# A change to a kernel

A Trainium2 kernel in raw Bass. Each change is traced through the code before it is run; then its result is given, and at the end why.

## The inputs

The reference program's inputs, by name, type and shape:

~~~text
x: float32 [32, 128, 128]
cond_1024: float32 [32, 128]
L0_cond_Wx: float32 [128, 512]
L0_cond_Wh: float32 [128, 512]
L0_cond_b: float32 [512]
L0_ffn_norm_weight: float32 [128]
L0_ffn_router_w: float32 [8, 128]
L0_ffn_sw1: float32 [128, 512]
L0_ffn_sb1: float32 [512]
L0_ffn_sw2: float32 [512, 128]
L0_ffn_sb2: float32 [128]
L0_ffn_ew1: float32 [8, 128, 512]
L0_ffn_eb1: float32 [8, 512]
L0_ffn_ew2: float32 [8, 512, 128]
L0_ffn_eb2: float32 [8, 128]
~~~

## The kernel

This version passes the check below. Parts that the changes do not touch are left out, as marked.

~~~python
import concourse.bass as bass
from concourse import mybir
# ... lines 3 to 8 stand in the diff
ACT = mybir.ActivationFunctionType
AX = mybir.AxisListType
N = 32
T = 128
D = 128
HID = 512
E = 8
X = E + 1
KT = HID // 128
GATES = 4
GS = 128 // N
STEPS = 16
TOK = STEPS * N
NG = STEPS // GS
CHUNKS = T // STEPS
TILES = X * KT
LEAD = 4
LAG = 3
ZB = 3
# ... lines 28 to 41 stand in the diff
class Segment:
    def __init__(self, ffn, lstm, base, start=LEAD, lead=LEAD, last=False, has_final=True):
        self.ffn, self.lstm, self.base = ffn, lstm, base
        self.first, self.last, self.tail = ffn is None, last, lstm is None
        self.has_final = has_final
        self.start, self.end = start, STEPS + lead
        self.before = STEPS + start
        self.steps = range(start, self.end)
# ... lines 50 to 67 stand in the diff
        n = self.end - self.start
        return range(TILES * (l - self.start) // n, TILES * (l - self.start + 1) // n)
    def first_layer(self, l):
        return list(range(LAG if l == self.start and self.ffn is not None else 0)) + [
            j + LAG for j in self.tiles_at(l) if j + LAG < TILES]
    def held_back(self, l):
# ... lines 74 to 94 stand in the diff
        def sb(name, shape, dt=F32):
            return ctx.enter_context(nc.sbuf_tensor(name, shape, dt))
        def ps(name):
# ... lines 98 to 111 stand in the diff
        b_round = sb("b_round", [64, D], F32R)
        b_parts = sb("b_parts", [64, D], F32R)
        gate_mask = sb("gate_mask", [64, GATES, 128])
        gate_maskr = sb("gate_maskr", [64, GATES, 128], F32R)
        gates = [sb(f"gates{s}", [128, GATES + 1, N]) for s in range(2)]
        uv = sb("uv", [128, 2, N])
        tanh_c = sb("tanh_c", [128, N])
        o_scaled = sb("o_scaled", [128, N])
        hs = sb("hs", [128, (STEPS + LEAD) * N])
        h_a, h_b = sb("h_a", [128, (STEPS + LEAD) * N], F16), sb("h_b", [128, (STEPS + LEAD) * N], F16)
        rw_parts = sb("rw_parts", [128, 3, E], BF16)
        rw_rest = sb("rw_rest", [128, 2, E])
# ... lines 124 to 129 stand in the diff
        ident, ones = sb("ident", [128, 128]), sb("ones", [128, 1])
        before = sb("before", [128, E, E])
        minus_half = sb("minus_half", [128, NG])
        stats = sb("stats", [128, NG, 1 + 3 * E])
        raw_logits = sb("raw_logits", [128, NG, E])
        var, rms = sb("var", [128, NG]), sb("rms", [128, NG])
        logits, probs = sb("logits", [128, NG, E]), sb("probs", [128, NG, E])
        above, equal = sb("above", [128, NG, E, E]), sb("equal", [128, NG, E, E])
        rank, chosen = sb("rank", [128, NG, E]), sb("chosen", [128, NG, E])
        total, total_inv = sb("total", [128, NG]), sb("total_inv", [128, NG])
        comb = sb("comb", [128, E, NG])
        comb_rows = sb("comb_rows", [E * NG, 128])
        comb_bc = sb("comb_bc", [128, E, TOK])
        xn = sb("xn", [128, TOK])
        xn_hi, xn_lo = sb("xn_hi", [128, TOK], F32R), sb("xn_lo", [128, TOK], F32R)
        w_raw = [sb(f"w_raw{x_}", [128, 2, HID]) for x_ in range(WRING)]
        w_hi = sb("w_hi", [128, X, 2, HID], F32R)
        w_lo = sb("w_lo", [128, X, 2, HID], F32R)
        h_full = [sb(f"h_full{s}", [128, TOK]) for s in range(RING)]
        h_hi = [sb(f"h_hi{s}", [128, TOK], F32R) for s in range(RING)]
# ... lines 150 to 155 stand in the diff
        spare_ps = ps("spare_ps")
        s_consts = sem("consts")
# ... lines 158 to 170 stand in the diff
        s_gates = sem("gates_summed")
        s_gates_act = sem("gates_tanh")
        s_uv = sem("uv_done")
        s_c = sem("cell_done")
        s_tanh_c = sem("tanh_c_done")
# ... lines 176 to 178 left out
        s_wh = sem("wh_split")
# ... lines 180 to 187 left out
        s_wt = sem("weighted_done")
        s_acc = sem("acc_done")
# ... lines 190 to 197 left out
        s_xhi = sem("xn_hi_done")
        s_xlo = sem("xn_lo_done")
        s_comb = sem("comb_done")
        s_masked = sem("ties_masked")
# ... lines 202 to 209 stand in the diff
        early = Segment(0, 1, len(intro.spare), start=FIRST_LEAD, has_final=False)
        loop_base = early.base + len(early.spare)
        loop_uses = len(Segment(1, 2, 0).spare)
        LOOP_END = CHUNKS - 2
        def looped(i):
            return Segment(i, i + 1, (i - 1) * loop_uses + loop_base)
        late = Segment(CHUNKS - 2, CHUNKS - 1, loop_base + (LOOP_END - 1) * loop_uses, last=True)
        outro = Segment(CHUNKS - 1, None, late.base + len(late.spare))
        FINAL_USE = outro.base + len(outro.spare)
        def run(eng, segment):
            segment(intro)
            segment(early)
            with eng.Fori(1, LOOP_END) as i:
                segment(looped(i))
# ... lines 224 to 250 stand in the diff
                sp.dma_start(w_raw[n % WRING][:, 1, :].rearrange("p (j o) -> p j o", j=KT),
                             w2.rearrange("(j p) o -> p j o", p=128)).then_inc(s_w[n], 16)
# ... lines 253 to 267 stand in the diff
                        for half in range(2):
                            wait(sp, s_wt, g.ffn * X - (0 if half else E // 2))
# ... lines 270 to 287 stand in the diff
            def ordered(ins):
                count[0] += 1
                ins.then_inc(s_const_step, 1)
                pool.wait_ge(s_const_step, count[0])
            nc.gpsimd.memset(b_rows[:, :], 0.0).then_inc(s_zeroed, 1)
            ordered(nc.gpsimd.memset(ident[:, :], 0.0))
            nc.gpsimd.affine_select(out=ident[:, :], in_=ident[:, :], compare_op=ALU.not_equal, fill=1.0, base=0,
                                    pattern=[[-1, 128]], channel_multiplier=1).then_inc(s_consts, 1)
            ordered(nc.gpsimd.memset(gate_mask[:, :, :], 0.0))
            ordered(nc.gpsimd.memset(b_scale[:, :], 0.5))
            for r in (0, 32):
                ordered(nc.gpsimd.affine_select(out=gate_mask[:, :, :], in_=gate_mask[:, :, :], compare_op=ALU.not_equal,
                                                fill=1.0, base=-r, pattern=[[-1, GATES], [0, 128]], channel_multiplier=1))
                ordered(nc.gpsimd.affine_select(out=b_scale[:, :], in_=b_scale[:, :], compare_op=ALU.not_equal,
                                                fill=1.0, base=-(r + GATES - 1), pattern=[[0, 1]], channel_multiplier=1))
            ordered(nc.gpsimd.memset(gates[0][:, GATES, :], 0.0))
            nc.gpsimd.memset(ones[:, :], 1.0).then_inc(s_consts, 1)
            ordered(nc.gpsimd.memset(before[:, :, :], 1.0))
            ordered(nc.gpsimd.affine_select(out=before[:, :, :], in_=before[:, :, :], compare_op=ALU.is_gt,
                                            fill=0.0, base=0, pattern=[[1, E], [-1, E]], channel_multiplier=0))
            nc.gpsimd.memset(minus_half[:, :], -0.5).then_inc(s_consts, 1)
            pool.wait_ge(s_consts, 3)
            def segment(g):
                for l in g.steps:
                    if l == g.stats_at:
                        pool.wait_ge(s_var, g.lstm + 1)
                        nc.gpsimd.tensor_tensor(rms[:, :], var[:, :], minus_half[:, :], ALU.pow).then_inc(s_rms, 1)
                        pool.wait_ge(s_rms, g.lstm + 1)
# ... lines 316 to 346 stand in the diff
                    act.wait_ge(s_copied, g.lstm)
                cols = slice(k * 128, (k + 1) * 128)
                nc.scalar.activation(h_sq[:, cols], hs[:, cols], ACT.Square).then_inc(s_sq, 1)
            def relu(g, j):
                J = g.ffn * TILES + j
                act.wait_ge(s_z, J + 1)
                wait(act, s_l2, J - RING + 1)
                bias = params[:, ROW_B1 + j:ROW_B1 + j + 1]
                if j % 2 == 0:
                    nc.scalar.activation(h_hi[j % RING][:, :], z_ps[j % ZB][:, :], ACT.Relu, bias=bias)
                nc.scalar.activation(h_full[j % RING][:, :], z_ps[j % ZB][:, :], ACT.Relu, bias=bias).then_inc(s_hf, 1)
            def segment(g):
                for l in g.steps:
                    if g.has_step(l):
                        s = g.step(l)
# ... lines 362 to 371 stand in the diff
                        nc.scalar.activation(tanh_c[:, :], gates[(l + 1) % 2][:, GATES, :], ACT.Tanh, scale=0.5).then_inc(s_tanh_c, 1)
                    if g.first and l < 2 * X:
                        n, w = l // 2, l % 2
# ... lines 375 to 422 stand in the diff
                if j % 2:
                    nc.vector.tensor_copy(h_hi[j % RING][:, :], h_full[j % RING][:, :]).then_inc(s_hi, 1)
                    dve.wait_ge(s_hi, g.ffn * (TILES // 2) + j // 2 + 1)
                nc.vector.tensor_tensor(h_lo[j % RING][:, :], h_full[j % RING][:, :],
                                        h_hi[j % RING][:, :].bitcast(F32), ALU.subtract).then_inc(s_lo, 1)
            def weigh(g, n):
                dve.wait_ge(s_l2, g.ffn * TILES + (n + 1) * KT)
                b2 = params[:, ROW_B2 + n:ROW_B2 + n + 1]
                if n == 0:
                    nc.vector.tensor_scalar(acc[:, :], eo_ps[0][:, :], b2, None, ALU.add).then_inc(s_wt, 1)
                else:
                    dve.wait_ge(s_bc[(n - 1) // (E // 2)], (g.ffn + 1) * 16)
                    wait(dve, s_acc, g.ffn * E + n - 2)
                    nc.vector.scalar_tensor_tensor(weighted[n % 2][:, :], eo_ps[n % 2][:, :], b2, comb_bc[:, n - 1, :],
# ... lines 437 to 445 stand in the diff
                dve.wait_ge(s_spare_read, g.use("scale") + 1)
                wait(dve, s_z, c * TILES)
                nc.vector.tensor_copy(xn_hi[:, :], xn[:, :]).then_inc(s_xhi, 1)
                dve.wait_ge(s_xhi, c + 1)
                nc.vector.tensor_tensor(xn_lo[:, :], xn[:, :], xn_hi[:, :].bitcast(F32), ALU.subtract).then_inc(s_xlo, 1)
            def compare(g):
                dve.wait_ge(s_probs, g.lstm + 1)
                other = probs[:, :, :].unsqueeze(2).broadcast_to([128, NG, E, E])
                own = probs[:, :, :].unsqueeze(3).broadcast_to([128, NG, E, E])
                nc.vector.tensor_tensor(above[:, :, :, :], other, own, ALU.is_gt).then_inc(s_route, 1)
                nc.vector.tensor_tensor(equal[:, :, :, :], other, own, ALU.is_equal).then_inc(s_route, 1)
            def choose(c):
                n = [2]
                def ordered(ins):
                    n[0] += 1
                    ins.then_inc(s_route, 1)
                    dve.wait_ge(s_route, c * ROUTE + n[0])
                dve.wait_ge(s_masked, (c + 1) * 2)
                ordered(nc.vector.tensor_reduce(rank[:, :, :], above[:, :, :, :], AX.X, ALU.add))
                ordered(nc.vector.scalar_tensor_tensor(chosen[:, :, :], rank[:, :, :], 1.5, probs[:, :, :], ALU.is_lt, ALU.mult))
                ordered(nc.vector.tensor_reduce(total[:, :], chosen[:, :, :], AX.X, ALU.add))
                ordered(nc.vector.tensor_scalar(total_inv[:, :], total[:, :], EPS_TOP, None, ALU.add))
                ordered(nc.vector.reciprocal(total[:, :], total_inv[:, :]))
                nc.vector.tensor_tensor(comb[:, :, :].rearrange("p e g -> p g e"), chosen[:, :, :],
                                        total[:, :].unsqueeze(2).broadcast_to([128, NG, E]), ALU.mult).then_inc(s_comb, 1)
                assert n[0] == ROUTE
            def segment(g):
                for l in g.steps:
                    if g.has_step(l):
                        s, now, nxt = g.step(l), gates[l % 2], gates[(l + 1) % 2]
                        dve.wait_ge(s_gates_act, s + 1)
                        wait(dve, s_c, s)
                        nc.vector.scalar_tensor_tensor(uv[:, :, :], now[:, 0:2, :], 1.0, now[:, 3:5, :], ALU.add, ALU.mult).then_inc(s_uv, 1)
                        dve.wait_ge(s_uv, s + 1)
                        nc.vector.scalar_tensor_tensor(nxt[:, GATES, :], uv[:, 1, :], 0.5, uv[:, 0, :], ALU.mult, ALU.add).then_inc(s_c, 1)
                        nc.vector.tensor_scalar(o_scaled[:, :], now[:, 2, :], 1.0, H_SCALE / 2, ALU.add, ALU.mult).then_inc(s_o, 1)
                    for j in g.held_back(l - 1):
                        split(g, j)
                    if g.has_step(l):
                        dve.wait_ge(s_tanh_c, s + 1)
                        dve.wait_ge(s_o, s + 1)
                        cols = slice(l * N, (l + 1) * N)
                        nc.vector.tensor_tensor(h_a[:, cols], o_scaled[:, :], tanh_c[:, :], ALU.mult).then_inc(s_ha, 1)
                        nc.vector.tensor_tensor(hs[:, cols], o_scaled[:, :], tanh_c[:, :], ALU.mult).then_inc(s_hs, 1)
# ... lines 490 to 497 stand in the diff
                        dve.wait_ge(s_spare_read, g.use("stats") + 1)
                        nc.vector.tensor_scalar(var[:, :], stats[:, :, 0], 1.0 / (D * H_SCALE * H_SCALE), EPS_RMS, ALU.mult, ALU.add).then_inc(s_var, 1)
                        nc.vector.tensor_reduce(raw_logits[:, :, :], stats[:, :, 1:].rearrange("p g (k e) -> p g e k", k=3),
                                                AX.X, ALU.add).then_inc(s_raw, 1)
# ... lines 502 to 509 stand in the diff
                        nc.vector.tensor_tensor(w_lo[:, n, w, :], w_raw[n % WRING][:, w, :], w_hi[:, n, w, :].bitcast(F32), ALU.subtract).then_inc(s_w_split, 1)
                    for j in g.taken_on(l):
                        split(g, j)
                    if l == g.scale_at:
                        split_xn(g)
                    if l == g.end - 1 and g.has_step(l):
                        lead = (g.end - STEPS) * N
                        dve.wait_ge(s_h, g.step(l) + 1)
                        for state in (h_a, h_b, hs):
                            last = nc.vector.tensor_copy(state[:, 0:lead], state[:, TOK:TOK + lead])
                        last.then_inc(s_copied, 1)
                    if l == g.start and g.ffn is not None:
                        choose(g.ffn)
# ... lines 523 to 548 stand in the diff
                bank = gate_ps[(l // GS) % 2]
                if g.first and l == 0:
                    for k in range(GATES):
                        c0 = k * 128
                        last = nc.tensor.matmul(bank[:, c0:c0 + N], wh[:, k * D:(k + 1) * D], h_init[:, :], start=False, stop=False,
                                                skip_group_check=True)
# ... lines 555 to 565 stand in the diff
                            if h is h_b and k == 0 and w == 0:
                                wait(pe, s_h, s)
                            last = nc.tensor.matmul(bank[:, c0:c0 + N], wh_parts[:, w, k * D:(k + 1) * D], h[:, cols], start=False,
                                                    stop=(l % GS == GS - 1), skip_group_check=True)
                last.then_inc(s_gates, 1)
            def layer1(g, j):
# ... lines 572 to 575 left out
                wait(pe, s_hf, J - ZB + 1)
# ... lines 577 to 582 left out
            def layer2(g, j):
# ... lines 584 to 586 left out
                if k == 0:
                    wait(pe, s_wt, g.ffn * X + (n - 1 if n else 0))
# ... lines 589 to 594 left out
            def broadcast_columns(src):
                for k in range(NG):
                    last = nc.tensor.transpose(spare_ps[:, k * 128:(k + 1) * 128], src(k).broadcast_to([128, 128]), ident[:, :])
                last.then_inc(s_spare, 1)
# ... lines 599 to 631 stand in the diff
                            nc.tensor.matmul(spare_ps[:, c0:c0 + 1], h_sq[:, cols], ones[:, :], start=True, stop=True)
                            parts = rw_parts[:, :, :].rearrange("p k e -> p (k e)")
                            nc.tensor.matmul(spare_ps[:, c0 + 1:c0 + 1 + 3 * E], h_a[:, cols], parts, start=True, stop=False)
                            last = nc.tensor.matmul(spare_ps[:, c0 + 1:c0 + 1 + 3 * E], h_b[:, cols], parts, start=False, stop=True)
                        last.then_inc(s_spare, 1)
                    if l == g.scale_at:
# ... lines 638 to 644 stand in the diff
                            layer1(g, j)
                    for j in g.tiles_at(l):
                        if j + LAG < TILES:
                            layer1(g, j + LAG)
                        layer2(g, j)
                    if l == g.start + 1 and g.ffn is not None:
                        pe.wait_ge(s_comb, g.ffn + 1)
                        to_spare(g.use("comb"))
                        nc.tensor.transpose(spare_ps[0:E * NG, 0:128], comb[:, :, :].rearrange("p e g -> p (e g)"), ident[:, :]).then_inc(s_spare, 1)
            run(pe, segment)
            final(CHUNKS - 1, FINAL_USE)
_INS = ['x', 'cond_1024', 'L0_cond_Wx', 'L0_cond_Wh', 'L0_cond_b', 'L0_ffn_norm_weight', 'L0_ffn_router_w', 'L0_ffn_sw1',
        'L0_ffn_sb1', 'L0_ffn_sw2', 'L0_ffn_sb2', 'L0_ffn_ew1', 'L0_ffn_eb1', 'L0_ffn_ew2', 'L0_ffn_eb2']
_OUTS = [((N, T, D), 'float32')]
def kernel(**inputs):
# ... lines 660 to 665 left out
    for name in _INS:
        a = _np.ascontiguousarray(inputs[name])
        arrays[f"in_{name}_dram"] = a
        args.append(nc.dram_tensor(f"in_{name}_dram", a.shape, _mybir.dt.from_np(a.dtype), kind="ExternalInput").ap())
    for i, (shape, dtype) in enumerate(_OUTS):
        dt = _mybir.dt.from_np(_np.dtype(dtype))
        args.append(nc.dram_tensor(f"out_{i}_dram", shape, dt, kind="ExternalOutput").ap())
# ... lines 673 to 675 left out
~~~

## The check

Each version is built for the chip and then run in the instruction-level simulator with its race detector on. The run must end, and the outputs must be finite and agree with the reference within bounds. A version can fail by a data race, a semaphore race, a deadlock, NaN or inf, wrong values, a read of memory that it has not written, or a refusal by the build. The simulator fills memory that was never written with NaN and refuses most reads of bytes that still belong to an earlier tile. The race detector takes semaphore waits and drains, with what follows from them, as order. Queue order serves between TensorE's matmuls and transposes, except in the row-tile case below; on another engine it does not order a compute instruction's write after an earlier compute instruction's read, whatever the distance. It also counts as data races, when nothing orders them, two engines on one PSUM bank and 32-partition quadrant, reads included; two matmuls from different row tiles of one tiling mode into one bank and quadrant; and two Pool instructions in which different Q7 cores both read or both write the same 16 partitions, the cores being counted from each operand's start partition. A wait on an engine's compute instruction covers its earlier compute instructions. Most reads of SBUF or PSUM bytes last written under another tensor's name are refused, padding included.

## Change 1, to the kernel above

~~~diff
--- before.py
+++ after.py
@@ -3,6 +3,7 @@
 from contextlib import ExitStack
 F32 = mybir.dt.float32
 F32R = mybir.dt.float32r
+I32 = mybir.dt.int32
 BF16 = mybir.dt.bfloat16
 F16 = mybir.dt.float16
 ALU = mybir.AluOpType
@@ -28,14 +29,15 @@
 WRING = 5
 RING = 6
 H_SCALE = 2.0 ** 12
+WH_SCALE = 2.0 ** 14
+WH_LEAST = 2.0 ** -40
 EPS_RMS = 1e-8
 EPS_TOP = 1e-6
 ROW_B1 = 0
 ROW_B2 = ROW_B1 + TILES
 ROW_NW = ROW_B2 + X
 ROW_RW = ROW_NW + 1
-ROW_H0 = ROW_RW + E
-ROWS = ROW_H0 + N
+ROWS = ROW_RW + E
 def wait(eng, sem, value):
     if not isinstance(value, int) or value > 0:
         eng.wait_ge(sem, value)
@@ -50,18 +52,18 @@
         self.stats_at, self.scale_at = (None, None) if self.tail else (self.end - lead // 2 - 1, self.end - lead // 2)
         self.spare = []
         if self.first:
-            self.spare += [("params", 0), ("xt", 0)]
+            self.spare += ["wh_max", "x_first", "h0", "params"]
         for l in self.steps:
             if self.transposes_x(l):
-                self.spare.append(("xt", l // GS + 1))
+                self.spare.append("x_next")
             if l == self.stats_at:
-                self.spare.append(("stats", 0))
+                self.spare.append("stats")
             if l == self.scale_at:
-                self.spare.append(("scale", 0))
-            if l == start + 1 and has_final:
-                self.spare.append(("final", 0))
+                self.spare.append("scale")
+            if l == start + 2 and has_final:
+                self.spare.append("final")
             if l == start + 1 and ffn is not None:
-                self.spare.append(("comb", 0))
+                self.spare.append("comb")
     def tiles_at(self, l):
         if self.ffn is None or l < self.start:
             return range(0)
@@ -74,21 +76,26 @@
         return [j for j in self.first_layer(l)[-1:] if j < TILES - 1]
     def taken_on(self, l):
         return [j for j in self.first_layer(l) if j not in self.held_back(l)]
+    def opening(self, l):
+        return [0] if l == self.start and self.ffn is not None else []
     def weighed_at(self, l):
         return [j // KT - 1 for j in self.tiles_at(l) if j >= KT and j % KT == 1] + [X - 1] * (
             l == self.end - 1 and self.ffn is not None)
+    def compares_at(self, l):
+        return not self.tail and l == self.end - 1
     def has_step(self, l):
         return not self.tail and not (self.last and l >= STEPS)
     def transposes_x(self, l):
-        return not self.tail and l % GS == 0 and not (self.last and l // GS + 1 >= NG)
+        return not self.tail and not self.last and l == STEPS - GS
     def primes(self, l):
-        return not self.tail and l % GS == 2 and not (self.last and l // GS + 1 >= NG)
-    def use(self, name, k=0):
-        return self.base + self.spare.index((name, k))
+        k = l // GS + 1
+        if self.tail or (self.last and k >= NG) or l % GS not in (1, 2):
+            return None
+        return k, range(0, 2) if l % GS == 1 else range(2, GATES)
+    def use(self, name):
+        return self.base + self.spare.index(name)
     def step(self, l):
         return self.lstm * STEPS + l
-    def group(self, l):
-        return self.lstm * NG + l // GS
 def adaln_ffn_kernel(nc, x, cond, Wx, Wh, b, nw, rw, sw1, sb1, sw2, sb2, ew1, eb1, ew2, eb2, out):
     ctx = ExitStack()
     with ctx:
@@ -98,14 +105,17 @@
             return ctx.enter_context(nc.psum_tensor(name, [128, 512], F32))
         def sem(name):
             return ctx.enter_context(nc.semaphore(name))
-        x_group = [sb(f"x_group{s}", [128, D]) for s in range(2)]
-        x_t = sb("x_t", [D, 128])
-        x_res = sb("x_res", [128, NG, D])
-        out_sb = sb("out_sb", [128, NG, D])
+        x_chunk = sb("x_chunk", [128, GS, D])
+        x_t = sb("x_t", [D, TOK])
+        x_res = sb("x_res", [128, GS, D])
+        out_sb = sb("out_sb", [128, GS, D])
         wx_raw, wh_raw = sb("wx_raw", [D, GATES * D]), sb("wh_raw", [D, GATES * D])
         wx, wh = sb("wx", [D, GATES * D]), sb("wh", [D, GATES * D])
-        wh_parts = sb("wh_parts", [D, 3, GATES * D], BF16)
-        wh_rest = sb("wh_rest", [D, 2, GATES * D])
+        wh_parts = sb("wh_parts", [D, 2, GATES * D], F16)
+        row_max, wh_max = sb("row_max", [D, 1]), sb("wh_max", [D, 1])
+        wh_top = sb("wh_top", [D, 1])
+        wh_top_inv = sb("wh_top_inv", [D, 1])
+        unit = sb("unit", [D, 5])
         b_rows = sb("b_rows", [64, D])
         b_scale = sb("b_scale", [64, 1])
         b_scaled = sb("b_scaled", [64, D])
@@ -124,6 +134,7 @@
         h_sq = sb("h_sq", [128, TOK])
         params_in = sb("params_in", [ROWS, D])
         params = sb("params", [D, ROWS])
+        h0_in = sb("h0_in", [N, D])
         h_init = sb("h_init", [128, N])
         nw_scaled = sb("nw_scaled", [128, 1])
         rw_scaled = sb("rw_scaled", [128, E])
@@ -150,6 +161,7 @@
         h_lo = [sb(f"h_lo{s}", [128, TOK], F32R) for s in range(RING)]
         weighted = [sb(f"weighted{s}", [128, TOK]) for s in range(2)]
         acc = sb("acc", [128, TOK])
+        summed = sb("summed", [128, TOK])
         gate_ps = [ps(f"gate_ps{s}") for s in range(2)]
         z_ps = [ps(f"z_ps{s}") for s in range(ZB)]
         eo_ps = [ps(f"eo_ps{s}") for s in range(2)]
@@ -158,13 +170,17 @@
         s_zeroed = sem("b_rows_zeroed")
         s_const_step = sem("const_step")
         s_params_in = sem("params_in_dma")
-        s_wlstm = sem("lstm_weights_dma")
+        s_wx_in, s_wh_in = sem("wx_dma"), sem("wh_dma")
         s_brow = sem("b_rows_dma")
         s_w = [sem(f"w_dma{x_}") for x_ in range(X)]
-        s_x = [sem(f"x_group_dma{s}") for s in range(2)]
+        s_x = sem("x_chunk_dma")
+        s_h0 = sem("h0_dma")
         s_res = sem("x_res_dma")
         s_out = sem("out_dma")
-        s_setup = sem("setup_dve")
+        s_setup = sem("bias_split")
+        s_params = sem("params_done")
+        s_row_max = sem("row_max_done")
+        s_unit = sem("unit_done")
         s_wx = sem("wx_scaled")
         s_spare = sem("spare_written")
         s_spare_read = sem("spare_read")
@@ -202,8 +218,11 @@
         s_row = sem("comb_rows_dma")
         s_bc = [sem(f"comb_bc_dma{s}") for s in range(2)]
         ROUTE = 7
-        SETUP = 6
-        SPLIT3 = 5
+        UNITS = 9
+        UNIT_WH, UNIT_WH_HALF, UNIT_WX, UNIT_WX_HALF, UNIT_TANH = range(5)
+        BIAS_STEPS = 3
+        WH_STEPS = 3
+        PARAM_STEPS = 7
         block = ctx.enter_context(nc.Block())
         FIRST_LEAD = 2
         intro = Segment(None, 0, 0, start=0, lead=FIRST_LEAD, has_final=False)
@@ -224,27 +243,23 @@
             segment(late)
             segment(outro)
         comb_dram = nc.dram_tensor("comb_scratch", (CHUNKS, E * TOK), F32, kind="Internal").ap()
-        x_by_group = x.rearrange("n (q t) d -> q t n d", t=GS)
-        x_by_chunk = x.rearrange("n (c g t) d -> c t n g d", g=NG, t=GS)
-        out_by_chunk = out.rearrange("n (c g t) d -> c t n g d", g=NG, t=GS)
+        x_by_chunk = x.rearrange("n (c g t) d -> c n g (t d)", g=NG, t=GS)
+        out_by_chunk = out.rearrange("n (c g t) d -> c n g (t d)", g=NG, t=GS)
         @block.sync
         def _(sp):
-            def load_group(q, slot):
-                for t in range(GS):
-                    sp.dma_start(x_group[slot][t * N:(t + 1) * N, :], x_by_group[q, t]).then_inc(s_x[slot], 16)
+            def load_x(c):
+                sp.dma_start(x_chunk[:, :, :].rearrange("p t d -> p (t d)"), x_by_chunk[c]).then_inc(s_x, 16)
             def load_residual(c):
-                for t in range(GS):
-                    sp.dma_start(x_res[t * N:(t + 1) * N, :, :], x_by_chunk[c, t]).then_inc(s_res, 16)
+                sp.dma_start(x_res[:, :, :].rearrange("p t d -> p (t d)"), x_by_chunk[c]).then_inc(s_res, 16)
             def store(c):
-                for t in range(GS):
-                    sp.dma_start(out_by_chunk[c, t], out_sb[t * N:(t + 1) * N, :, :]).then_inc(s_out, 16)
+                sp.dma_start(out_by_chunk[c], out_sb[:, :, :].rearrange("p t d -> p (t d)")).then_inc(s_out, 16)
             rows = [(ROW_B1, sb1.rearrange("(j p) -> j p", p=128)), (ROW_B1 + KT, eb1.rearrange("e (j p) -> (e j) p", p=128)),
                     (ROW_B2, sb2.rearrange("(a p) -> a p", a=1)), (ROW_B2 + 1, eb2),
-                    (ROW_NW, nw.rearrange("(a p) -> a p", a=1)), (ROW_RW, rw), (ROW_H0, cond)]
-            load_group(0, 0)
+                    (ROW_NW, nw.rearrange("(a p) -> a p", a=1)), (ROW_RW, rw)]
+            load_x(0)
+            sp.dma_start(h0_in[:, :], cond).then_inc(s_h0, 16)
             for r, src in rows:
                 sp.dma_start(params_in[r:r + src.shape[0], :], src).then_inc(s_params_in, 16)
-            load_group(1, 1)
             def load_expert(n):
                 w1, w2 = (sw1, sw2) if n == 0 else (ew1[n - 1], ew2[n - 1])
                 sp.dma_start(w_raw[n % WRING][:, 0, :], w1).then_inc(s_w[n], 16)
@@ -253,15 +268,11 @@
             for n in range(WRING):
                 load_expert(n)
             def segment(g):
-                if g.first:
-                    sp.wait_ge(s_spare, g.use("xt", 0) + 1)
-                    load_group(2, 0)
+                if not g.tail and not g.last:
+                    sp.wait_ge(s_spare, g.use("x_first") + 1 if g.first else g.base)
+                    load_x(g.lstm + 1)
                 for l in g.steps:
                     if l == g.start + 1 and g.ffn is not None:
-                        if g.has_final:
-                            sp.wait_ge(s_spare_read, g.use("final") + 1)
-                            store(g.ffn - 1)
-                        load_residual(g.ffn)
                         sp.wait_ge(s_spare_read, g.use("comb") + 1)
                         sp.dma_start(comb_dram[g.ffn].rearrange("(r t) -> r t", t=128), comb_rows[:, :]).then_inc(s_row, 16)
                         sp.wait_ge(s_row, (g.ffn + 1) * 16)
@@ -270,18 +281,19 @@
                             sp.dma_start(comb_bc[:, half * E // 2:(half + 1) * E // 2, :].rearrange("p e t -> p (e t)"),
                                          comb_dram[g.ffn, half * E // 2 * TOK:(half + 1) * E // 2 * TOK].partition_broadcast(128)
                                          ).then_inc(s_bc[half], 16)
+                    if l == g.start + 2 and g.ffn is not None:
+                        if g.has_final:
+                            sp.wait_ge(s_spare_read, g.use("final") + 1)
+                            store(g.ffn - 1)
+                        load_residual(g.ffn)
                     n = WRING + l // 2 - 1
                     if g.first and l % 2 == 0 and WRING <= n < X:
                         sp.wait_ge(s_w_split, 2 * (n - WRING + 1))
                         load_expert(n)
-                    if g.transposes_x(l) and not g.last:
-                        k = l // GS + 1
-                        wait(sp, s_spare, g.use("xt", k) + 1)
-                        load_group(g.group(l) + 3, k % 2)
             run(sp, segment)
             sp.wait_ge(s_spare_read, FINAL_USE + 1)
             store(CHUNKS - 1)
-            sp.wait_ge(s_out, 16 * GS * CHUNKS)
+            sp.wait_ge(s_out, 16 * CHUNKS)
         @block.gpsimd
         def _(pool):
             count = [0]
@@ -316,31 +328,38 @@
                         pool.wait_ge(s_raw, g.lstm + 1)
                         nc.gpsimd.tensor_tensor(logits[:, :, :], raw_logits[:, :, :],
                                                 rms[:, :].unsqueeze(2).broadcast_to([128, NG, E]), ALU.mult).then_inc(s_logits, 1)
-                    for n in g.weighed_at(l):
-                        if n > 0:
-                            pool.wait_ge(s_wt, g.ffn * X + n + 1)
-                            wait(pool, s_acc, g.ffn * E + n - 1)
-                            nc.gpsimd.tensor_tensor(acc[:, :], acc[:, :], weighted[n % 2][:, :], ALU.add).then_inc(s_acc, 1)
-                    if l == g.scale_at:
+                    if g.compares_at(l):
                         pool.wait_ge(s_route, g.lstm * ROUTE + 2)
                         nc.gpsimd.tensor_tensor(equal[:, :, :, :], equal[:, :, :, :],
                                                 before[:, :, :].unsqueeze(1).broadcast_to([128, NG, E, E]), ALU.mult).then_inc(s_masked, 1)
                         pool.wait_ge(s_masked, g.lstm * 2 + 1)
                         nc.gpsimd.tensor_tensor(above[:, :, :, :], above[:, :, :, :], equal[:, :, :, :], ALU.add).then_inc(s_masked, 1)
+                    for n in g.weighed_at(l):
+                        if n > 0:
+                            pool.wait_ge(s_wt, g.ffn * X + n + 1)
+                            wait(pool, s_acc, g.ffn * E + n - 1)
+                            if n < X - 1:
+                                nc.gpsimd.tensor_tensor(acc[:, :], acc[:, :], weighted[n % 2][:, :], ALU.add).then_inc(s_acc, 1)
+                            else:
+                                if g.has_final:
+                                    pool.wait_ge(s_spare, g.use("final") + 1)
+                                def by_step(tile):
+                                    return tile[:, :].rearrange("p (g t n) -> p t n g", g=NG, t=GS)
+                                nc.gpsimd.tensor_tensor(summed[:, :].rearrange("p (t n g) -> p t n g", t=GS, n=N),
+                                                        by_step(acc), by_step(weighted[n % 2]), ALU.add).then_inc(s_acc, 1)
             run(pool, segment)
         @block.scalar
         def _(act):
-            act.dma_start(wx_raw[:, :], Wx).then_inc(s_wlstm, 16)
-            act.dma_start(wh_raw[:, :], Wh).then_inc(s_wlstm, 16)
+            act.dma_start(wh_raw[:, :], Wh).then_inc(s_wh_in, 16)
+            act.dma_start(wx_raw[:, :], Wx).then_inc(s_wx_in, 16)
             act.wait_ge(s_zeroed, 1)
             for r in (0, 32):
                 act.dma_start(b_rows[r:r + GATES, :], b.rearrange("(g p) -> g p", p=128)).then_inc(s_brow, 16)
-            act.wait_ge(s_wlstm, 32)
+            act.wait_ge(s_wx_in, 16)
+            act.wait_ge(s_unit, UNITS)
             S = (GATES - 1) * D
-            nc.scalar.mul(wx[:, 0:S], wx_raw[:, 0:S], 0.5)
-            nc.scalar.mul(wx[:, S:], wx_raw[:, S:], 1.0)
-            nc.scalar.mul(wh[:, 0:S], wh_raw[:, 0:S], 0.5 / H_SCALE)
-            nc.scalar.mul(wh[:, S:], wh_raw[:, S:], 1.0 / H_SCALE).then_inc(s_wx, 1)
+            nc.scalar.mul(wx[:, 0:S], wx_raw[:, 0:S], unit[:, UNIT_WX_HALF:UNIT_WX_HALF + 1])
+            nc.scalar.mul(wx[:, S:], wx_raw[:, S:], unit[:, UNIT_WX:UNIT_WX + 1]).then_inc(s_wx, 1)
             def squares(g, k):
                 act.wait_ge(s_hs, g.step(GS * (k + 1)))
                 if k == 0 and not g.first:
@@ -362,10 +381,10 @@
                         act.wait_ge(s_gates, s + 1)
                         nc.scalar.activation(gates[l % 2][:, 0:GATES, :],
                                              gate_ps[(l // GS) % 2][:, :].rearrange("p (g t n) -> p g t n", g=GATES, n=N)[:, :, l % GS, :],
-                                             ACT.Tanh).then_inc(s_gates_act, 1)
+                                             ACT.Tanh, scale=unit[:, UNIT_TANH:UNIT_TANH + 1]).then_inc(s_gates_act, 1)
                     if not g.tail and l % GS == 0 and GS <= l <= STEPS:
                         squares(g, l // GS - 1)
-                    for j in g.held_back(l - 1):
+                    for j in g.held_back(l - 1) + g.opening(l):
                         relu(g, j)
                     if g.has_step(l):
                         act.wait_ge(s_c, s + 1)
@@ -375,48 +394,70 @@
                         act.wait_ge(s_w[n], 32)
                         nc.scalar.copy(w_hi[:, n, w, :], w_raw[n % WRING][:, w, :]).then_inc(s_w_hi, 1)
                     for j in g.taken_on(l):
-                        relu(g, j)
+                        if j not in g.opening(l):
+                            relu(g, j)
                     if l == g.scale_at:
                         act.wait_ge(s_logits, g.lstm + 1)
                         nc.scalar.activation(probs[:, :, :], logits[:, :, :], ACT.Sigmoid).then_inc(s_probs, 1)
             run(act, segment)
         @block.vector
         def _(dve):
-            setup = [0]
-            def ordered(ins):
-                setup[0] += 1
-                ins.then_inc(s_setup, 1)
-                dve.wait_ge(s_setup, setup[0])
-            dve.wait_ge(s_spare, intro.use("params") + 1)
-            ordered(nc.vector.tensor_copy(params[:, :], spare_ps[:, 0:ROWS]))
-            nc.vector.tensor_scalar(h_init[:, :], params[:, ROW_H0:ROW_H0 + N], H_SCALE, None, ALU.mult).then_inc(s_spare_read, 1)
-            ordered(nc.vector.tensor_scalar(nw_scaled[:, :], params[:, ROW_NW:ROW_NW + 1], 1.0 / H_SCALE, None, ALU.mult))
-            dve.wait_ge(s_spare, intro.use("xt", 0) + 1)
-            nc.vector.tensor_copy(x_t[:, :], spare_ps[:, 0:128]).then_inc(s_spare_read, 1)
+            def evacuate_x():
+                nc.vector.tensor_copy(x_t[:, :].rearrange("p (g t n) -> p t n g", g=NG, t=GS),
+                                      spare_ps[:, :].rearrange("p (t n g) -> p t n g", t=GS, n=N)).then_inc(s_spare_read, 1)
+            def chain(sem):
+                n = [0]
+                def step(ins):
+                    n[0] += 1
+                    ins.then_inc(sem, 1)
+                    dve.wait_ge(sem, n[0])
+                    return n[0]
+                return step
+            S = (GATES - 1) * D
+            dve.wait_ge(s_wh_in, 16)
+            nc.vector.tensor_reduce(row_max[:, :], wh_raw[:, :], AX.X, ALU.max, apply_absolute_value=True).then_inc(s_row_max, 1)
+            dve.wait_ge(s_spare, intro.use("wh_max") + 1)
+            nc.vector.tensor_reduce(wh_max[:, :], spare_ps[:, 0:128], AX.X, ALU.max).then_inc(s_spare_read, 1)
+            dve.wait_ge(s_spare_read, intro.use("wh_max") + 1)
+            scale = chain(s_unit)
+            scale(nc.vector.tensor_scalar(row_max[:, :], wh_max[:, :], WH_LEAST, None, ALU.max))
+            scale(nc.vector.tensor_scalar(wh_top[:, :].bitcast(I32), row_max[:, :].bitcast(I32), 0x7F800000, None, ALU.bitwise_and))
+            scale(nc.vector.reciprocal(wh_top_inv[:, :], wh_top[:, :]))
+            for column, factor in ((UNIT_WH, WH_SCALE), (UNIT_WH_HALF, WH_SCALE / 2), (UNIT_WX, WH_SCALE * H_SCALE),
+                                   (UNIT_WX_HALF, WH_SCALE * H_SCALE / 2)):
+                nc.vector.tensor_scalar(unit[:, column:column + 1], wh_top_inv[:, :], factor, None, ALU.mult).then_inc(s_unit, 1)
+            nc.vector.tensor_scalar(unit[:, UNIT_TANH:UNIT_TANH + 1], wh_top[:, :], 1.0 / (WH_SCALE * H_SCALE), None, ALU.mult).then_inc(s_unit, 1)
+            dve.wait_ge(s_unit, UNITS)
+            wh_step = chain(s_wh)
+            nc.vector.tensor_scalar(wh[:, 0:S], wh_raw[:, 0:S], unit[:, UNIT_WH_HALF:UNIT_WH_HALF + 1], None, ALU.mult)
+            wh_step(nc.vector.tensor_scalar(wh[:, S:], wh_raw[:, S:], unit[:, UNIT_WH:UNIT_WH + 1], None, ALU.mult))
+            dve.wait_ge(s_spare, intro.use("x_first") + 1)
+            evacuate_x()
+            dve.wait_ge(s_spare, intro.use("h0") + 1)
+            nc.vector.tensor_scalar(h_init[:, :], spare_ps[:, 0:N], H_SCALE, None, ALU.mult).then_inc(s_spare_read, 1)
+            bias_step = chain(s_setup)
             dve.wait_ge(s_brow, 32)
             dve.wait_ge(s_consts, 3)
-            ordered(nc.vector.tensor_scalar(b_scaled[:, :], b_rows[:, :], b_scale[:, 0:1], None, ALU.mult))
-            ordered(nc.vector.tensor_copy(b_round[:, :], b_scaled[:, :]))
+            bias_step(nc.vector.tensor_scalar(b_scaled[:, :], b_rows[:, :], b_scale[:, 0:1], unit[0:64, UNIT_WX:UNIT_WX + 1], ALU.mult, ALU.mult))
+            bias_step(nc.vector.tensor_copy(b_round[:, :], b_scaled[:, :]))
             nc.vector.tensor_copy(gate_maskr[:, :, :], gate_mask[:, :, :])
             nc.vector.tensor_copy(b_parts[0:32, :], b_scaled[0:32, :])
-            ordered(nc.vector.tensor_tensor(b_parts[32:64, :], b_scaled[32:64, :], b_round[32:64, :].bitcast(F32), ALU.subtract))
-            ordered(nc.vector.tensor_scalar(rw_scaled[:, :], params[:, ROW_RW:ROW_RW + E], nw_scaled[:, 0:1], None, ALU.mult))
-            assert setup[0] == SETUP
-            n = [0]
-            def split3(parts, rest, whole):
-                def step(ins):
-                    n[0] += 1
-                    ins.then_inc(s_wh, 1)
-                    dve.wait_ge(s_wh, n[0])
-                step(nc.vector.tensor_copy(parts[:, 0, :], whole))
-                step(nc.vector.tensor_tensor(rest[:, 0, :], whole, parts[:, 0, :], ALU.subtract))
-                step(nc.vector.tensor_copy(parts[:, 1, :], rest[:, 0, :]))
-                step(nc.vector.tensor_tensor(rest[:, 1, :], rest[:, 0, :], parts[:, 1, :], ALU.subtract))
-                step(nc.vector.tensor_copy(parts[:, 2, :], rest[:, 1, :]))
-            dve.wait_ge(s_wx, 1)
-            split3(wh_parts, wh_rest, wh[:, :])
-            split3(rw_parts, rw_rest, rw_scaled[:, :])
-            assert n[0] == 2 * SPLIT3
+            bias_step(nc.vector.tensor_tensor(b_parts[32:64, :], b_scaled[32:64, :], b_round[32:64, :].bitcast(F32), ALU.subtract))
+            wh_step(nc.vector.tensor_copy(wh_parts[:, 0, :], wh[:, :]))
+            nc.vector.tensor_tensor(wh_parts[:, 1, :], wh[:, :], wh_parts[:, 0, :], ALU.subtract).then_inc(s_wh, 1)
+            def prepare_params():
+                step = chain(s_params)
+                dve.wait_ge(s_spare, intro.use("params") + 1)
+                nc.vector.tensor_copy(params[:, :], spare_ps[:, 0:ROWS]).then_inc(s_spare_read, 1)
+                dve.wait_ge(s_spare_read, intro.use("params") + 1)
+                step(nc.vector.tensor_scalar(nw_scaled[:, :], params[:, ROW_NW:ROW_NW + 1], 1.0 / H_SCALE, None, ALU.mult))
+                step(nc.vector.tensor_scalar(rw_scaled[:, :], params[:, ROW_RW:ROW_RW + E], nw_scaled[:, 0:1], None, ALU.mult))
+                step(nc.vector.tensor_copy(rw_parts[:, 0, :], rw_scaled[:, :]))
+                step(nc.vector.tensor_tensor(rw_rest[:, 0, :], rw_scaled[:, :], rw_parts[:, 0, :], ALU.subtract))
+                step(nc.vector.tensor_copy(rw_parts[:, 1, :], rw_rest[:, 0, :]))
+                step(nc.vector.tensor_tensor(rw_rest[:, 1, :], rw_rest[:, 0, :], rw_parts[:, 1, :], ALU.subtract))
+                last = step(nc.vector.tensor_copy(rw_parts[:, 2, :], rw_rest[:, 1, :]))
+                assert last == PARAM_STEPS
             def split(g, j):
                 J = g.ffn * TILES + j
                 dve.wait_ge(s_hf, J + 1)
@@ -437,9 +478,9 @@
                                                    ALU.add, ALU.mult).then_inc(s_wt, 1)
             def final(ffn, use):
                 dve.wait_ge(s_spare, use + 1)
-                dve.wait_ge(s_res, 16 * GS * (ffn + 1))
-                wait(dve, s_out, 16 * GS * ffn)
-                nc.vector.tensor_tensor(out_sb[:, :, :], spare_ps[:, :].rearrange("p (g d) -> p g d", g=NG),
+                dve.wait_ge(s_res, 16 * (ffn + 1))
+                wait(dve, s_out, 16 * ffn)
+                nc.vector.tensor_tensor(out_sb[:, :, :], spare_ps[:, :].rearrange("p (t d) -> p t d", t=GS),
                                         x_res[:, :, :], ALU.add).then_inc(s_spare_read, 1)
             def split_xn(g):
                 c = g.lstm
@@ -490,8 +531,8 @@
                         dve.wait_ge(s_hs, s + 1)
                         nc.vector.tensor_tensor(h_b[:, cols], hs[:, cols], h_a[:, cols], ALU.subtract).then_inc(s_h, 1)
                     if g.transposes_x(l):
-                        wait(dve, s_spare, g.use("xt", l // GS + 1) + 1)
-                        nc.vector.tensor_copy(x_t[:, :], spare_ps[:, 0:128]).then_inc(s_spare_read, 1)
+                        dve.wait_ge(s_spare, g.use("x_next") + 1)
+                        evacuate_x()
                     if l == g.stats_at:
                         dve.wait_ge(s_spare, g.use("stats") + 1)
                         nc.vector.tensor_copy(stats[:, :, :], spare_ps[:, 0:NG * (1 + 3 * E)].rearrange("p (g k) -> p g k", g=NG)).then_inc(s_spare_read, 1)
@@ -502,8 +543,10 @@
                     if l == g.scale_at:
                         dve.wait_ge(s_spare, g.use("scale") + 1)
                         nc.vector.scalar_tensor_tensor(xn[:, :], hs[:, 0:TOK], nw_scaled[:, 0:1], spare_ps[:, :], ALU.mult, ALU.mult).then_inc(s_spare_read, 1)
-                    if l == g.start + 1 and g.has_final:
+                    if l == g.start + 2 and g.has_final:
                         final(g.ffn - 1, g.use("final"))
+                    if g.first and l == 1:
+                        prepare_params()
                     if g.first and l < 2 * X:
                         n, w = l // 2, l % 2
                         dve.wait_ge(s_w_hi, l + 1)
@@ -523,26 +566,30 @@
                     if l == g.start + 1 and g.ffn is not None:
                         dve.wait_ge(s_spare, g.use("comb") + 1)
                         nc.vector.tensor_copy(comb_rows[:, :], spare_ps[0:E * NG, 0:128]).then_inc(s_spare_read, 1)
+                    if g.compares_at(l):
+                        compare(g)
                     for n in g.weighed_at(l):
                         weigh(g, n)
-                    if l == g.scale_at:
-                        compare(g)
             run(dve, segment)
             final(CHUNKS - 1, FINAL_USE)
         @block.tensor
         def _(pe):
             def to_spare(g_use):
                 wait(pe, s_spare_read, g_use)
-            def transpose_x(q_slot, q_use, waits):
-                pe.wait_ge(s_x[q_slot], waits)
-                to_spare(q_use)
-                nc.tensor.transpose(spare_ps[:, 0:128], x_group[q_slot][:, :], ident[:, :]).then_inc(s_spare, 1)
-            def prime(q_bank):
-                bank = gate_ps[q_bank]
-                nc.tensor.matmul(bank[:, :], b_parts[:, :], gate_maskr[:, :, :].rearrange("p g c -> p (g c)"), start=True, stop=False,
-                                 skip_group_check=True)
-                for k in range(GATES):
-                    nc.tensor.matmul(bank[:, k * 128:(k + 1) * 128], wx[:, k * D:(k + 1) * D], x_t[:, :], start=False, stop=False,
+            def transpose_x(c, use):
+                pe.wait_ge(s_x, 16 * (c + 1))
+                to_spare(use)
+                for t in range(GS):
+                    last = nc.tensor.transpose(spare_ps[:, t * 128:(t + 1) * 128], x_chunk[:, t, :], ident[:, :])
+                last.then_inc(s_spare, 1)
+            def prime(group, which):
+                bank = gate_ps[group % 2]
+                if 0 in which:
+                    nc.tensor.matmul(bank[:, :], b_parts[:, :], gate_maskr[:, :, :].rearrange("p g c -> p (g c)"), start=True,
+                                     stop=False, skip_group_check=True)
+                for k in which:
+                    nc.tensor.matmul(bank[:, k * 128:(k + 1) * 128], wx[:, k * D:(k + 1) * D],
+                                     x_t[:, (group % NG) * 128:(group % NG + 1) * 128], start=False, stop=False,
                                      skip_group_check=True)
             def lstm_step(g, l):
                 s = g.step(l)
@@ -555,11 +602,11 @@
                     last.then_inc(s_gates, 1)
                     return
                 if g.first and l == 1:
-                    pe.wait_ge(s_wh, SPLIT3)
+                    pe.wait_ge(s_wh, WH_STEPS)
                 prev = l - 1 if l > g.start else g.before - 1
                 cols = slice(prev * N, (prev + 1) * N)
                 wait(pe, s_ha, s)
-                for h, parts in ((h_a, (0, 1, 2)), (h_b, (0, 1))):
+                for h, parts in ((h_a, (0, 1)), (h_b, (0,))):
                     for k in range(GATES):
                         c0 = k * 128 + (l % GS) * N
                         for w in parts:
@@ -599,33 +646,39 @@
             def final(ffn, use):
                 pe.wait_ge(s_acc, E * (ffn + 1))
                 to_spare(use)
-                for k in range(NG):
-                    last = nc.tensor.transpose(spare_ps[:, k * 128:(k + 1) * 128], acc[:, k * 128:(k + 1) * 128], ident[:, :])
+                for k in range(GS):
+                    last = nc.tensor.transpose(spare_ps[:, k * 128:(k + 1) * 128], summed[:, k * 128:(k + 1) * 128], ident[:, :])
                 last.then_inc(s_spare, 1)
             def segment(g):
                 if g.first:
                     pe.wait_ge(s_consts, 1)
-                    pe.wait_ge(s_params_in, 7 * 16)
-                    nc.tensor.transpose(spare_ps[:, 0:ROWS], params_in[:, :], ident[0:ROWS, 0:ROWS]).then_inc(s_spare, 1)
-                    transpose_x(0, g.use("xt", 0), 16 * GS)
-                    pe.wait_ge(s_setup, SETUP)
+                    pe.wait_ge(s_row_max, 1)
+                    nc.tensor.transpose(spare_ps[:, 0:128], row_max[:, 0:1].broadcast_to([128, 128]), ident[:, :]).then_inc(s_spare, 1)
+                    transpose_x(0, g.use("x_first"))
+                    pe.wait_ge(s_h0, 16)
+                    to_spare(g.use("h0"))
+                    nc.tensor.transpose(spare_ps[:, 0:N], h0_in[:, :], ident[0:N, 0:N]).then_inc(s_spare, 1)
+                    pe.wait_ge(s_setup, BIAS_STEPS)
                     pe.wait_ge(s_wx, 1)
-                    wait(pe, s_spare_read, g.use("xt", 0) + 1)
-                    prime(0)
+                    wait(pe, s_spare_read, g.use("h0") + 1)
+                    prime(0, range(GATES))
                 for l in g.steps:
-                    k = l // GS + 1
                     if g.has_step(l):
                         lstm_step(g, l)
+                    if g.first and l == 0:
+                        pe.wait_ge(s_params_in, 6 * 16)
+                        to_spare(g.use("params"))
+                        nc.tensor.transpose(spare_ps[:, 0:ROWS], params_in[:, :], ident[0:ROWS, 0:ROWS]).then_inc(s_spare, 1)
                     if g.transposes_x(l):
-                        transpose_x(k % 2, g.use("xt", k), (g.lstm * (NG // 2) + k // 2 + 1) * (16 * GS))
+                        transpose_x(g.lstm + 1, g.use("x_next"))
                     if g.primes(l):
-                        if ("xt", k) in g.spare:
-                            wait(pe, s_spare_read, g.use("xt", k) + 1)
-                        prime(k % 2)
+                        if l == STEPS - GS + 1:
+                            wait(pe, s_spare_read, g.use("x_next") + 1)
+                        prime(*g.primes(l))
                     if l == g.stats_at:
                         pe.wait_ge(s_sq, NG * (g.lstm + 1))
                         if g.first:
-                            pe.wait_ge(s_wh, 2 * SPLIT3)
+                            pe.wait_ge(s_params, PARAM_STEPS)
                         to_spare(g.use("stats"))
                         for q in range(NG):
                             cols, c0 = slice(q * 128, (q + 1) * 128), q * (1 + 3 * E)
@@ -638,7 +691,7 @@
                         pe.wait_ge(s_rms, g.lstm + 1)
                         to_spare(g.use("scale"))
                         broadcast_columns(lambda k: rms[:, k:k + 1])
-                    if l == g.start + 1 and g.has_final:
+                    if l == g.start + 2 and g.has_final:
                         final(g.ffn - 1, g.use("final"))
                     if g.ffn is not None and l == g.start:
                         for j in range(LAG):
~~~

### Trace

1. Hunks in order.
 - Constants: I32, WH_SCALE, WH_LEAST; ROW_H0 removed, so ROWS = ROW_RW + E.
 - Segment: spare uses renamed; "final" moved to start+2; new opening, compares_at, primes; one x transpose per chunk at l = 12.
 - SBUF: x_chunk, x_t [D, 512], x_res, out_sb, F16 wh_parts, row_max, wh_max, wh_top, wh_top_inv, unit, h0_in, summed.
 - Semaphores: s_wx_in, s_wh_in, s_x, s_h0, s_params, s_row_max, s_unit. Constants: UNITS = 9, BIAS_STEPS = 3, WH_STEPS = 3, PARAM_STEPS = 7.
 - SP: whole-chunk loads and stores, h0 load, store moved to start+2.
 - Pool: masking at end-1; last add goes to summed in (t n g) order.
 - ACT: wx scaled by unit, tanh scaled by unit, relu of tile 0 brought forward.
 - DVE: new prologue, prepare_params, evacuate_x, compare at end-1.
 - PE: new prologue, split priming, summed transposed, two F16 weight parts.

2. Spare order. The intro list is wh_max 0, x_first 1, h0 2, params 3, x_next 4, stats 5, scale 6. PE issues wh_max, x_first, h0, then params after step 0, then x_next at l = 12, stats at 16, scale at 17. DVE increments s_spare_read in the same order. In later segments comb is at the end of start+1 and final at start+2, matching the list. The counts agree.

3. x_chunk reuse. SP waits for s_spare 2 in the intro, or g.base later, before `load_x(g.lstm + 1)`. Base 7 in the early segment includes the intro's x_next. PE waits `s_x` at 16 * (c + 1), and the previous load has been consumed before the next is issued, so no two loads share the count in flight. The source is [32, 4, 512] and the destination [128, 512]: the element counts match and partition = n*4 + g. Whether the builder wants equal dims is not settled by the printed lines; this stays a small doubt.

4. x_t and priming. At l = 12 DVE overwrites x_t after s_spare shows the x_next transposes; the previous reader is prime(3) at l = 9 and 10, earlier on PE. At l = 13 `wait(pe, s_spare_read, g.use("x_next") + 1)` precedes prime(4, 0..1) on bank 0. Bank 0 was last read by ACT at step 11; `wait(pe, s_ha, s)` at step 13 covers step 12 and hence that read. The intro ends at l = 17 with half of group 5 primed, and early starts at l = 2 with `range(2, GATES)` of group 1, the same bank 1. Closed.

5. acc and summed. weigh n = 0 writes acc at start+2 (j = 5). In that iteration final runs earlier on DVE and waits s_spare for final, which PE raised after `pe.wait_ge(s_acc, E * (ffn + 1))`; so Pool's last read of acc is done. Pool overwrites summed only after `pool.wait_ge(s_spare, g.use("final") + 1)`. The column order t*128 + n*4 + g matches x_res partitions n*4 + g. Closed.

6. Routing move. compare(g) now comes at end-1 before weigh, and Pool masks at end-1 before its adds. DVE raises s_route by 2, Pool raises s_masked by 2, and the next segment's choose waits (c + 1) * 2. Choose for the earlier chunk ran at start, before this compare. No cycle.

7. The wh maximum. DVE waits s_wh_in 16, writes row_max, raises s_row_max; PE waits 1 and transposes a broadcast of it, so every partition holds all 128 row maxima. DVE reduces spare_ps, raises s_spare_read to 1 and waits for it. row_max is rewritten only after s_spare 1, so PE has read it. The masking op reads and writes int32 views. The Trainium skill's page on DVE scalar operands gives a raw 32-bit immediate in bit-vector mode, so the mask keeps the exponent and wh_top is a power of two. Then wh / wh_top * 2^14 is below 2^15, inside F16, and tanh's scale undoes 2^26 / wh_top. The numbers would be right.

8. The unit counter. Do the increments of s_unit reach what is waited for? `scale = chain(s_unit)` starts at n = 0.
 - `scale(... row_max ... WH_LEAST ...)`: increment to 1, wait 1.
 - `scale(... bitwise_and)`: increment to 2, wait 2.
 - `scale(nc.vector.reciprocal(...))`: increment to 3, wait 3.
 - The loop has the tuples UNIT_WH, UNIT_WH_HALF, UNIT_WX, UNIT_WX_HALF: four increments, to 7.
 - The UNIT_TANH tensor_scalar: increment to 8.
 - Next is `dve.wait_ge(s_unit, UNITS)` with `UNITS = 9`.
 The name s_unit is new in this diff, so no left-out unchanged line can raise it. The row_max reduce raises s_row_max and the wh_max reduce raises s_spare_read; neither touches s_unit. The only other use is `act.wait_ge(s_unit, UNITS)`, a wait. The final value is 8, so both waits stay unsatisfied.

9. Is 9 perhaps reached by a second count? `chain` adds exactly `ins.then_inc(sem, 1)` per call, and each call carries one instruction. Unlike the other sequences there is no assert that compares the count with UNITS, so nothing catches it at trace time. `range(5)` gives five columns; 3 + 5 = 8. The mismatch stands.

10. Other counts for comparison. Bias: b_scaled, b_round, b_parts subtract = 3 = BIAS_STEPS. wh: second scale, first F16 part, second F16 part = 3 = WH_STEPS. Params: nw, rw, copy, subtract, copy, subtract, copy = 7, asserted. params_in has six DMAs and PE waits 6 * 16. s_out and s_res count one DMA per chunk. Only UNITS disagrees.

11. What follows from the stuck wait. DVE never scales wh, never evacuates x_first, never reaches the bias split. ACT stops before wx. PE can transpose wh_max and x_first (s_spare_read is 1), then stops at `to_spare(g.use("h0"))`, which needs 2. SP stops later on s_w_split or spare counts. Pool waits for s_var. No engine can raise s_unit again, on any schedule.

12. Weighing: the unit counter is met in the prologue and is certain. The DMA shape doubt in step 3 would come at build but is unsupported. No data race was found on the way to the stall: before it DVE touches only row_max, wh_max, wh_top, wh_top_inv and unit, each behind a wait. The forecast is a hang, with DVE and ACT waiting for s_unit to reach 9 when it stops at 8.

Verdict before the run: it deadlocks (chance of passing: 3 in 100).

### Result

The version deadlocked.

~~~text
DeadlockException: Deadlock detected!
simulate(): machine quiescent with 22 timeline(s) still parked — deadlock:
  core 0 I-1398: parked on SemWait { wait: SyncWait { sync_type: semaphore, id: 123, ant_name: Some("unit_done"), wait_mode: sem_ge_imm, wait_value: Some(9), wait_reg: None }, receive_overhead_ns: 7 }
  core 0 I-212: parked on SemWait { wait: SyncWait { sync_type: semaphore, id: 149, ant_name: Some("var_done"), wait_mode: sem_ge_imm, wait_value: Some(1), wait_reg: None }, receive_overhead_ns: 35 }
  core 0 I-3175: parked on SemWait { wait: SyncWait { sync_type: semaphore, id: 126, ant_name: Some("spare_read"), wait_mode: sem_ge_imm, wait_value: Some(2), wait_reg: None }, receive_overhead_ns: 29 }
  core 0 I-413: parked on SemWait { wait: SyncWait { sync_type: semaphore, id: 123, ant_name: Some("unit_done"), wait_mode: sem_ge_imm, wait_value: Some(9), wait_reg: None }, receive_overhead_ns: 8 }
[cut]
~~~

## Trying a fix

Step 8 found it: I-1398 and I-413 wait for "unit_done" to reach 9, while s_unit ends at 8; I-3175's wait for "spare_read" 2 follows from it. All eight results are needed and present, so `UNITS` must be 8.

~~~diff
--- before.py
+++ after.py
@@ -219,5 +219,5 @@
         s_bc = [sem(f"comb_bc_dma{s}") for s in range(2)]
         ROUTE = 7
-        UNITS = 9
+        UNITS = 8
         UNIT_WH, UNIT_WH_HALF, UNIT_WX, UNIT_WX_HALF, UNIT_TANH = range(5)
         BIAS_STEPS = 3
~~~

Three chained steps, four unit columns and UNIT_TANH raise s_unit to 8, so both waits pass only after every column is written. No space or order changes. The remaining risk is a second fault hidden by the stall: the [32, 4, 512] against [128, 512] load shapes built already, but their values, the routing move and the split priming have not yet run. Their counts agree, so passing is likely. Chance of passing: 93 in 100.

The patched version passed the check.

The run confirms that with `UNITS = 8` both waits on `s_unit` pass and the rest of the change meets the check; the patched version was not run on a chip. The patch cures the fault: the waits still cover all eight instructions, so it adds no order and gives up no part of the change. No other printed count needs mending.

## Why change 1 failed

The rule comes from the code: a wait for at least 9 cannot pass on a counter that ends at 8. Before the change `wx` and `wh` were scaled by constants, so no unit counter existed, and `assert setup[0] == SETUP` tied the prologue's hand-written total to its count. A chip would hang too: the Trainium skill's page on debugging hangs lists unsatisfiable semaphore waits among the causes.

The trace in hindsight. The forecast was right, by the real cause; step 8 decided it.

Step 9 is false in "Unlike the other sequences there is no assert": `bias_step` and `wh_step` carry no assert either; only the `s_params` chain and `choose` do. The finding does not rest on this. Step 12 is loose in "DVE touches only row_max, wh_max, wh_top, wh_top_inv and unit": those are what it writes, and before the stall it also reads `wh_raw` and `spare_ps`, behind the waits on `s_wh_in` and `s_spare`.

Step 11's "s_w_split or spare counts" was left open. The code settles it: `load_x(1)` needs `s_spare` 2, which PE reaches, so SP parks at the first `sp.wait_ge(s_w_split, ...)`, for 2.

Step 3's doubt about the x_chunk DMA dimensions is settled for the build and simulator, because the patched version, with only `UNITS` changed, passes. That pass also meets the checks behind steps 4 to 7 and 10, and shows nothing about the chip.

To carry over. When a change adds a semaphore whose waits use a hand-written total, count every increment, with loop trips and chained helper calls, and compare the sum with the constant, above all where no assert ties the two together.
